# Redistribution of PSUM banks between attention score tiles and the rotating side-job banks

A Trainium2 kernel in raw Bass, reviewed for correctness before it was run.

## The reference

~~~python
import numpy as np
import jax
import jax.numpy as jnp
def _softmax(x, axis=-1):
    return jax.nn.softmax(x, axis=axis)
def _gelu(x):
    return jax.nn.gelu(x, approximate=True)
def _silu(x):
    return jax.nn.silu(x)
def _sigmoid(x):
    return jax.nn.sigmoid(x)
def _layernorm(x, axis=-1, eps=1e-05):
    m = jnp.mean(x, axis=axis, keepdims=True)
    v = jnp.var(x, axis=axis, keepdims=True)
    return (x - m) / jnp.sqrt(v + eps)
def _scatter_add(tgt, idx, src, axis=0):
    return tgt.at[idx].add(src)
def _segment_sum(src, seg, n):
    return jax.ops.segment_sum(src, seg, n)
kernel_name = 'mk_sandwich_d1_jaxref_r8_494994'
def setup_inputs(seed: int=0):
    np.random.seed(seed)
    _w = jnp.asarray
    def _L0_attn_setup():
        import jax, jax.numpy as jnp
        import numpy as np
        B, S, D = (2, 256, 128)
        H, DH = (16, 64)
        DQL, DKVL = (64, 64)
        DR = 64
        TOPK = 64
        LN_EPS = 1e-05
        ROPE_BASE = 10000.0
        def _rope_tables(seq_len, dim):
            inv_freq = 1.0 / ROPE_BASE ** (np.arange(0, dim, 2, dtype=np.float32) / dim)
            t = np.arange(seq_len, dtype=np.float32)
            freqs = np.outer(t, inv_freq)
            cos = np.concatenate([np.cos(freqs), np.cos(freqs)], -1)[:, ::2]
            sin = np.concatenate([np.sin(freqs), np.sin(freqs)], -1)[:, ::2]
            return (jnp.asarray(cos), jnp.asarray(sin))
        def _apply_rope_subspace(x, d_rope):
            s = x.shape[-2]
            cos, sin = _rope_tables(s, d_rope)
            xr, xp = (x[..., :d_rope], x[..., d_rope:])
            e, o = (xr[..., 0::2], xr[..., 1::2])
            rot = jnp.stack([e * cos - o * sin, e * sin + o * cos], axis=-1).reshape(xr.shape)
            return jnp.concatenate([rot, xp], axis=-1)
        def _reference_tuple_inner(x, w_down_q, w_down_kv, w_up_q, w_up_k, w_up_v, w_out, ln_scale, ln_bias):
            b, s, d = x.shape
            residual = x
            mu = jnp.mean(x, axis=-1, keepdims=True)
            var = jnp.mean((x - mu) ** 2, axis=-1, keepdims=True)
            h = (x - mu) * jax.lax.rsqrt(var + LN_EPS) * ln_scale + ln_bias
            c_q = h @ w_down_q.T
            c_kv = h @ w_down_kv.T
            q = (c_q @ w_up_q.T).reshape(b, s, H, DH).transpose(0, 2, 1, 3)
            k = (c_kv @ w_up_k.T).reshape(b, s, H, DH).transpose(0, 2, 1, 3)
            v = (c_kv @ w_up_v.T).reshape(b, s, H, DH).transpose(0, 2, 1, 3)
            q = _apply_rope_subspace(q, DR)
            k = _apply_rope_subspace(k, DR)
            scale = 1.0 / np.sqrt(DH).astype(np.float32)
            scores = jnp.einsum('bhqd,bhkd->bhqk', q, k) * scale
            _, indices = jax.lax.top_k(scores, min(TOPK, s))
            attn = jax.nn.softmax(scores, axis=-1)
            out = jnp.einsum('bhqk,bhkd->bhqd', attn, v)
            out = out.transpose(0, 2, 1, 3).reshape(b, s, H * DH)
            out = out @ w_out.T + residual
            return (out, indices.astype(jnp.int64))
        key = jax.random.key(seed)
        ks = jax.random.split(key, 7)
        init = lambda k, shape: jax.random.normal(k, shape, jnp.float32) * 0.02
        return {'x': jax.random.normal(ks[0], (B, S, D), jnp.float32), 'w_down_q': init(ks[1], (DQL, D)), 'w_down_kv': init(ks[2], (DKVL, D)), 'w_up_q': init(ks[3], (H * DH, DQL)), 'w_up_k': init(ks[4], (H * DH, DKVL)), 'w_up_v': init(ks[5], (H * DH, DKVL)), 'w_out': init(ks[6], (D, H * DH)), 'ln_scale': jnp.ones((D,), jnp.float32), 'ln_bias': jnp.zeros((D,), jnp.float32)}
    _L0_attn_in = _L0_attn_setup()
    def _L0_ffn_setup():
        import jax, jax.numpy as jnp
        import numpy as np
        TOP_K = 2
        key = jax.random.key(seed)
        k1, k2, k3, k4, k5 = jax.random.split(key, 5)
        B, S, D, F, E = (2, 128, 128, 256, 8)
        return {'x': jax.random.normal(k1, (B, S, D), dtype=jnp.float32), 'router_kernel_DE': jax.random.normal(k2, (D, E), dtype=jnp.float32) * 0.02, 'kernel_gating_EDF': jax.random.normal(k3, (E, D, F), dtype=jnp.float32) * 0.02, 'kernel_up_EDF': jax.random.normal(k4, (E, D, F), dtype=jnp.float32) * 0.02, 'kernel_down_EFD': jax.random.normal(k5, (E, F, D), dtype=jnp.float32) * 0.02}
    _L0_ffn_in = _L0_ffn_setup()
    _d = {'L0_attn_x': _L0_attn_in['x'], 'L0_attn_w_down_q': _L0_attn_in['w_down_q'], 'L0_attn_w_down_kv': _L0_attn_in['w_down_kv'], 'L0_attn_w_up_q': _L0_attn_in['w_up_q'], 'L0_attn_w_up_k': _L0_attn_in['w_up_k'], 'L0_attn_w_up_v': _L0_attn_in['w_up_v'], 'L0_attn_w_out': _L0_attn_in['w_out'], 'L0_attn_ln_scale': _L0_attn_in['ln_scale'], 'L0_attn_ln_bias': _L0_attn_in['ln_bias'], 'L0_ffn_router_kernel_DE': _L0_ffn_in['router_kernel_DE'], 'L0_ffn_kernel_gating_EDF': _L0_ffn_in['kernel_gating_EDF'], 'L0_ffn_kernel_up_EDF': _L0_ffn_in['kernel_up_EDF'], 'L0_ffn_kernel_down_EFD': _L0_ffn_in['kernel_down_EFD']}
    _x0 = _d['L0_attn_x']
    _d['L0_attn_x'] = jax.random.normal(jax.random.fold_in(jax.random.key(seed), 1), (4, 1024, 128), dtype=_x0.dtype)
    del _x0
    return _d
def reference(L0_attn_x, L0_attn_w_down_q, L0_attn_w_down_kv, L0_attn_w_up_q, L0_attn_w_up_k, L0_attn_w_up_v, L0_attn_w_out, L0_attn_ln_scale, L0_attn_ln_bias, L0_ffn_router_kernel_DE, L0_ffn_kernel_gating_EDF, L0_ffn_kernel_up_EDF, L0_ffn_kernel_down_EFD):
    def _L0_attn_ref(x, w_down_q, w_down_kv, w_up_q, w_up_k, w_up_v, w_out, ln_scale, ln_bias):
        import jax, jax.numpy as jnp
        import numpy as np
        B, S, D = (2, 256, 128)
        H, DH = (16, 64)
        DQL, DKVL = (64, 64)
        DR = 64
        TOPK = 64
        LN_EPS = 1e-05
        ROPE_BASE = 10000.0
        def _rope_tables(seq_len, dim):
            inv_freq = 1.0 / ROPE_BASE ** (np.arange(0, dim, 2, dtype=np.float32) / dim)
            t = np.arange(seq_len, dtype=np.float32)
            freqs = np.outer(t, inv_freq)
            cos = np.concatenate([np.cos(freqs), np.cos(freqs)], -1)[:, ::2]
            sin = np.concatenate([np.sin(freqs), np.sin(freqs)], -1)[:, ::2]
            return (jnp.asarray(cos), jnp.asarray(sin))
        def _apply_rope_subspace(x, d_rope):
            s = x.shape[-2]
            cos, sin = _rope_tables(s, d_rope)
            xr, xp = (x[..., :d_rope], x[..., d_rope:])
            e, o = (xr[..., 0::2], xr[..., 1::2])
            rot = jnp.stack([e * cos - o * sin, e * sin + o * cos], axis=-1).reshape(xr.shape)
            return jnp.concatenate([rot, xp], axis=-1)
        def _reference_tuple_inner(x, w_down_q, w_down_kv, w_up_q, w_up_k, w_up_v, w_out, ln_scale, ln_bias):
            b, s, d = x.shape
            residual = x
            mu = jnp.mean(x, axis=-1, keepdims=True)
            var = jnp.mean((x - mu) ** 2, axis=-1, keepdims=True)
            h = (x - mu) * jax.lax.rsqrt(var + LN_EPS) * ln_scale + ln_bias
            c_q = h @ w_down_q.T
            c_kv = h @ w_down_kv.T
            q = (c_q @ w_up_q.T).reshape(b, s, H, DH).transpose(0, 2, 1, 3)
            k = (c_kv @ w_up_k.T).reshape(b, s, H, DH).transpose(0, 2, 1, 3)
            v = (c_kv @ w_up_v.T).reshape(b, s, H, DH).transpose(0, 2, 1, 3)
            q = _apply_rope_subspace(q, DR)
            k = _apply_rope_subspace(k, DR)
            scale = 1.0 / np.sqrt(DH).astype(np.float32)
            scores = jnp.einsum('bhqd,bhkd->bhqk', q, k) * scale
            _, indices = jax.lax.top_k(scores, min(TOPK, s))
            attn = jax.nn.softmax(scores, axis=-1)
            out = jnp.einsum('bhqk,bhkd->bhqd', attn, v)
            out = out.transpose(0, 2, 1, 3).reshape(b, s, H * DH)
            out = out @ w_out.T + residual
            return (out, indices.astype(jnp.int64))
        return _reference_tuple_inner(x, w_down_q, w_down_kv, w_up_q, w_up_k, w_up_v, w_out, ln_scale, ln_bias)[0]
    def _L0_ffn_ref(x, router_kernel_DE, kernel_gating_EDF, kernel_up_EDF, kernel_down_EFD):
        import jax, jax.numpy as jnp
        import numpy as np
        TOP_K = 2
        E = router_kernel_DE.shape[-1]
        x = x.astype(jnp.float32)
        logits_BSE = jnp.einsum('BSD,DE->BSE', x, router_kernel_DE)
        probs_BSE = jax.nn.softmax(logits_BSE.astype(jnp.float32), axis=-1)
        weights_BSK, indices_BSK = jax.lax.top_k(probs_BSE, TOP_K)
        norm_weights_BSK = jax.nn.softmax(weights_BSK, axis=-1)
        one_hot_BSKE = jax.nn.one_hot(indices_BSK, num_classes=E, dtype=x.dtype)
        full_weights_BSE = jnp.sum(one_hot_BSKE * norm_weights_BSK[..., None], axis=2)
        gating_BSEF = jnp.einsum('BSD,EDF->BSEF', x, kernel_gating_EDF)
        act_BSEF = jax.nn.silu(gating_BSEF)
        up_BSEF = jnp.einsum('BSD,EDF->BSEF', x, kernel_up_EDF)
        fuse_BSEF = act_BSEF * up_BSEF
        down_BSED = jnp.einsum('BSEF,EFD->BSED', fuse_BSEF, kernel_down_EFD)
        out_BSD = jnp.einsum('BSED,BSE->BSD', down_BSED, full_weights_BSE)
        return out_BSD.astype(jnp.float32)
    x = L0_attn_x
    x = x + _layernorm(_L0_attn_ref(_layernorm(x, axis=-1), L0_attn_w_down_q, L0_attn_w_down_kv, L0_attn_w_up_q, L0_attn_w_up_k, L0_attn_w_up_v, L0_attn_w_out, L0_attn_ln_scale, L0_attn_ln_bias), axis=-1)
    x = x + _layernorm(_L0_ffn_ref(_layernorm(x, axis=-1), L0_ffn_router_kernel_DE, L0_ffn_kernel_gating_EDF, L0_ffn_kernel_up_EDF, L0_ffn_kernel_down_EFD), axis=-1)
    return x
_drawn_inputs = setup_inputs
def setup_inputs(seed=0):
    import zlib
    import numpy as np
    out = dict(_drawn_inputs(seed))
    spreads = {'L0_attn_ln_scale': (1.0, 0.6), 'L0_attn_ln_bias': (0.0, 0.46)}
    factors = {'L0_attn_w_down_q': 8.0,
     'L0_attn_w_down_kv': 3.359,
     'L0_attn_w_up_q': 8.0,
     'L0_attn_w_up_k': 8.0,
     'L0_attn_w_up_v': 3.452,
     'L0_attn_w_out': 3.817}
    for name, (base, spread) in spreads.items():
        noise = np.random.default_rng([zlib.crc32(name.encode()), seed]).standard_normal(out[name].shape)
        drawn = base * np.exp(spread * noise) if base else spread * noise
        out[name] = jnp.asarray(drawn.astype(out[name].dtype))
    for name, factor in factors.items():
        out[name] = (out[name] * factor).astype(out[name].dtype)
    return out
~~~

## The kernel before

This version passed the check below.

Parts that the change does not touch are left out, as marked.

~~~python
from contextlib import ExitStack
from itertools import count
import math
import numpy as np
import concourse.bass as bass
from concourse import mybir
F32 = mybir.dt.float32
F16 = mybir.dt.float16
BF16 = mybir.dt.bfloat16
U32 = mybir.dt.uint32
I32 = mybir.dt.int32
ALU = mybir.AluOpType
ACT = mybir.ActivationFunctionType
AX = mybir.AxisListType.X
P = 128
B, S, D = 4, 1024, 128
H, DH = 16, 64
E, F = 8, 256
LN_EPS = 1e-5
ROPE_BASE = 10000.0
LOWEST = -3.0e38
SCALE = 1.0 / 8.0
TILES = S // P
HALF = 512
CHUNKS = S // HALF
HALF_TILES = HALF // P
PAIRS = H // 2
STEPS = 16
FT = F // P
VW = 130
VLO = VW - DH
GROUPS = PAIRS * B
LAST = GROUPS - 1
CHOICES = 2
UNIT = 256
UNIT_ROWS = UNIT // P
EARLY = B - 1
SORTED = (CHOICES * S * EARLY + E * (UNIT - 1)) // UNIT
COLUMNS = -(-SORTED // 4) * 4
MOST_UNITS = S * EARLY // UNIT
SLOTS = E * MOST_UNITS * UNIT
ALL_SLOTS = SLOTS + (SORTED - CHOICES * MOST_UNITS) * UNIT
QUARTERS = S // UNIT
DENSE = QUARTERS * E
UNITS = SORTED + DENSE
W_SCALE = 64.0
DOWN_LAG = 2
SLOTS_IN = 8
ROWS_OUT = 4
IDS_AT_ONCE = 4
WEIGHT_PARTS = 4
PROJ = ((1, 0), (1, 1), (0, 0), (0, 1))
SCANS = 2 * TILES
SCORE_BANKS, JOB_BANKS = 3, 2
ROPE_BANK = JOB_BANKS
KEY_TILES = 2 * STEPS
LAG = 3
READY_PAIRS = 3
PROJ_STEPS = (0, 4, 8, 12)
SUM_STEPS = (2, 6, 10, 14)
LOW_ROTATED_STEPS = (3, 7, 11, 15)
DIFF_STEP = 8
ATTN_STEPS, OUT_STEPS, ADD_STEPS = (1, 5), (7, 9), (10, 14)
TURN_STEPS = (9, 1)
W_TURN_STEP, MIX_STEP, WEIGHTS_STEP = 10, 12, 9
DVE_STEPS = (4, 8, 12)
SENDING = range(14, 30)
LATE_DVE_STEPS = {GROUPS - 2: (1, 3, 5, 7, 9, 11, 13, 15), GROUPS - 1: (0, 1, 2, 4, 5, 6, 8, 9, 10, 12, 13, 14)}
OUT_TURNS = ((1, 10), (1, 12))
STAT0_AT, MEANS0_AT, DEV0_AT, INV0_AT = ((1, 14), (1, 15)), (2, 1), (2, 2), (2, 4)
AGAIN_TURNS = ((2, 10), (2, 12))
STAT1_AT, MEANS1_AT, DEV1_AT, INV1_AT = ((2, 14), (2, 15)), (3, 1), (3, 2), (3, 4)
NORM_AT = ((3, 5), (3, 7), (3, 9), (3, 11))
Z_TURNS = ((3, 12), (3, 14))
HIGH_AT = ((3, 13), (3, 15))
LOGITS_AT, ROUTER_EXP_AT = (3, 15), (4, 0)
ROUTE_AT = ((3, 15), (4, 1), (4, 10), (4, 12), (4, 14))
RANK_AT, PLACE_AT = (5, 10), (7, 10)
LOW_AT = ((5, 12), (5, 14))
def front_at(b):
    k = 4 if b == 1 else 0
    return {**{("norm", t): (k, 2 + t) for t in range(TILES)}, ("x", 0): (k, 11), ("x", 1): (k, 13),
            ("latent", 0): (k, 14), ("latent", 1): (k, 15), ("rows", 0): (6, 14)}
ROUTE, LAST_ROUTE = 10, 15
FILLS = 19
def batch_of(g):
    return g // PAIRS
def jobs_in(g, s):
    jobs = []
    if g < LAST:
        jobs += [(0, ("diff", g + 1, s)), (2, ("base", g + 1, s))]
        if s == TURN_STEPS[0]:
            jobs.append((1, ("turn", g + 1, 0)))
    if g and s == TURN_STEPS[1]:
        jobs.append((1, ("turn", g, 1)))
    if g < LAST - 1 and s in PROJ_STEPS:
        jobs.append((3, ("proj", g + 2, PROJ_STEPS.index(s))))
    for c in range(CHUNKS):
        if g and s == ATTN_STEPS[c]:
            jobs.append((3, ("attn", g - 1, c)))
        if g and s == OUT_STEPS[c]:
            jobs.append((3, ("out", g - 1, c)))
    if g < PAIRS and s in (W_TURN_STEP, MIX_STEP):
        jobs.append((3, ("wturn" if s == W_TURN_STEP else "mix", g, 0)))
    epoch, at = g // PAIRS, (g % PAIRS, s)
    if epoch < B - 1:
        jobs += [(1, (kind, epoch + 1, half)) for (kind, half), when in front_at(epoch + 1).items()
                 if when == at and kind != "norm"]
    if epoch:
        for half in range(CHUNKS):
            if at == OUT_TURNS[half]:
                jobs.append((1, ("tokens", epoch - 1, half)))
            if at == AGAIN_TURNS[half]:
                jobs.append((1, ("again", epoch - 1, half)))
            if at == Z_TURNS[half]:
                jobs.append((1, ("input", epoch - 1, half)))
        if at == LOGITS_AT:
            jobs.append((1, ("logits", epoch - 1, 0)))
        if at == RANK_AT:
            jobs.append((1, ("rank", epoch - 1, 0)))
    return sorted(jobs, key=lambda job: job[0])
FRONT_PROJ = [[("proj", n, j) for j in range(4)] for n in range(2)]
FRONT_SCANS = [[(kind, 0, m) for m in range(TILES * a, TILES * (a + 1)) for kind in ("diff", "base")] for a in range(2)]
FRONT_TURNS = [("turn", 0, a) for a in range(2)]
FRONT_JOBS = FRONT_PROJ[0] + FRONT_PROJ[1] + FRONT_SCANS[0] + FRONT_TURNS[:1] + FRONT_SCANS[1] + FRONT_TURNS[1:]
ATTENTION_JOBS = [job for g in range(GROUPS) for s in range(STEPS) for _, job in jobs_in(g, s)]
def place_jobs():
    banks, before, last, turn = {}, {}, {}, 0
    for job in FRONT_JOBS + ATTENTION_JOBS:
        if job[0] == "proj" and job[1] >= 2:
            at = ROPE_BANK
        else:
            at, turn = turn % JOB_BANKS, turn + 1
        banks[job], before[job], last[at] = at, last.get(at), job
    return banks, before
BANK_OF, BEFORE = place_jobs()
def dve_steps(g):
    return LATE_DVE_STEPS.get(g, DVE_STEPS)
def pool_steps(g):
    return tuple(s for s in range(STEPS) if s not in dve_steps(g))
def low_parts_done(g, step):
    of = pool_steps if step in pool_steps(g) else dve_steps
    return of is pool_steps, sum(len(of(k)) for k in range(g)) + of(g).index(step) + 1
def lows_rotated(n, j):
    return 2 * n if n < 2 else 4 + 4 * (n - 2) + (j + 1)
def swap_slot(n, j):
    return j if n < 2 else j % 2
def swaps_in(n, j):
    return 32 * (n + 1) if n < 2 else 32 * (2 + 2 * (n - 2) + j // 2 + 1)
def quarter_before(n, j):
    if n == 0:
        return 0
    if n == 1 or (n == 2 and j < 2):
        return 4 * (n - 1) + j + 1
    return 4 * n + j - 1
SENT = [(b, t, k) for b in range(EARLY) for t in range(TILES) for k in range(CHOICES)]
SEND_AT = [(g, s) for g in SENDING for s in (5, 15)]
SEND_AT += [(g, s) for g in (30, 31) for s in range(1, STEPS, 2)]
assert len(SEND_AT) == len(SENT)
FIRST_GATHER = 2
PE_TOKENS, PE_AGAIN, PE_INPUT, PE_LOGITS = 3, 8, 15, 18
ACT_INPUT, ACT_REXP = (15, 16), 20
DVE_RES, DVE_STAT0, DVE_MEANS0 = (3, 4), (4, 5), 6
DVE_ADD, DVE_STAT1, DVE_MEANS1, DVE_INPUT = (9, 10), (10, 11), 12, (16, 17)
NORM_ROOTS, CHOICE_ROOTS = (4, 2), 1
LAST_ROOTS = sum(NORM_ROOTS) + CHOICE_ROOTS
DVE_ROUTE = (18, 21, 22, 23, 24, 25, 26)
FINAL = ((0, range(0, 4)), (0, range(4, 8)), (1, range(0, 4)), (1, range(4, 8)), (EARLY, range(0, 4)), (EARLY, range(4, 6)),
         (2, range(0, 4)), (2, range(4, 8)), (EARLY, range(6, 8)))
WEIGHED = [j for j, (n, _) in enumerate(FINAL) if n < EARLY]
FINAL_AT = {
    "weigh": {0: 7, 1: 12, 2: 17, 3: 22, 6: 27, 7: 32},
    "sums": {0: 8, 1: 13, 2: 18, 3: 23, 6: 28, 7: 32},
    "stats": {0: 9, 1: 14, 2: 19, 3: 24, 4: 21, 5: 26, 6: 30, 7: 33, 8: 33},
    "means": {0: 10, 1: 15, 2: 20, 3: 25, 4: 22, 5: 27, 6: 31, 7: 33, 8: 33},
    "norm": {0: 20, 1: 21, 2: 30, 3: 29, 4: 31, 5: 33, 6: 33, 7: 35, 8: 34},
    "result": {0: 21, 1: 22, 2: 31, 3: 30, 7: 36, 8: 35}}
ROOTS = ((0, 1), (2, 3, 4), (5, 6), (7, 8))
ROOTS_BEHIND = {28: (0,), 41: (1,)}
SHIFTS_AT = (19, 28, 33, 34)
LAST_STEPS = (("roots", 2), ("add", 4), ("add", 5), ("roots", 3), ("add", 6))
ADDED_LAST = tuple(j for kind, j in LAST_STEPS if kind == "add")
RESULT_ORDER = (0, 1, 3, 2, 4, 5, 6, 8, 7)
LAST_FINAL = 37
def last_steps_done(kind, j):
    if (kind, j) not in LAST_STEPS:
        return LAST_ROOTS + 2 * (j + 1)
    behind = LAST_STEPS[:LAST_STEPS.index((kind, j)) + 1]
    return LAST_ROOTS + 2 * behind[0][1] + sum(2 if k == "roots" else 1 for k, _ in behind)
def done_by(step, j):
    order = sorted(FINAL_AT[step], key=lambda i: (FINAL_AT[step][i], i))
    return order.index(j) + 1
def final_steps(unit, *kinds):
    return [(kind, j) for kind in kinds for j in sorted(FINAL_AT[kind]) if FINAL_AT[kind][j] == unit - SORTED]
def root_columns(k):
    sizes = [sum(len(FINAL[j][1]) for j in group) for group in ROOTS]
    return slice(sum(sizes[:k]), sum(sizes[:k + 1]))
def part_columns(j):
    order = [i for group in ROOTS for i in group]
    first = sum(len(FINAL[i][1]) for i in order[:order.index(j)])
    return range(first, first + len(FINAL[j][1]))
def program(nc, x, w_pairs, w_out, w_down, ln_scale, ln_bias, router, w_gate, w_up, w_dn,
            rope_cos, rope_sin, identity, expert_rows, expert_ids, out):
    with ExitStack() as ctx:
        def sb(name, shape, dt=F32, where=ctx):
            return where.enter_context(nc.sbuf_tensor(name, shape, dt))
        def sem(name):
            return ctx.enter_context(nc.semaphore(name))
        slots = nc.dram_tensor("slots", (ALL_SLOTS, D), F32, kind="Internal").ap()
        clear_rows = 4 * UNIT
        x1_kept = nc.dram_tensor("x1_kept", (EARLY, P, TILES * D), F32, kind="Internal").ap()
        psum = ctx.enter_context(nc.psum_tensor("psum", [P, 8, HALF], F32))
        score_ps = [psum[:, i] for i in range(SCORE_BANKS)]
        bank = [psum[:, SCORE_BANKS + i] for i in range(JOB_BANKS + 1)]
        outacc = psum[:, 6:8]
        latent_ps = psum[:, 0:2]
        turn_ps = psum[:, 6:8]
        first_rows_ps = psum[:, 2]
        gate_ps = [psum[:, i] for i in range(2)]
        up_ps = [psum[:, 2 + i] for i in range(2)]
        zt_ps = psum[:, 4].bitcast(F16)[:, 0:2 * UNIT]
        down_ps, zt_bank = psum[:, 5], psum[:, 4]
        side_ps = [psum[:, 6 + i] for i in range(2)]
        def flat(t):
            return t.rearrange("p a n -> p (a n)")
        ident = sb("ident", [P, P])
        ident_half = sb("ident_half", [P, P], F16)
        above = sb("above", [P, P], F16)
        ones = sb("ones", [P, P], F16)
        eps = sb("eps", [P, 1])
        eps_twice = sb("eps_twice", [P, 1])
        warm = sb("warm", [P, 1])
        spare = sb("spare", [P, 16])
        minus_half = sb("minus_half", [P, 1])
        euler = sb("euler", [P, 1])
        root_var = sb("root_var", [P, TILES])
        x_sb = sb("x_sb", [P, TILES, D])
        res_sb = sb("res_sb", [P, TILES, D])
        next_sb = sb("next_sb", [P, TILES, D])
        z_sb = res_sb
        zT = next_sb[:].rearrange("p t d -> p (t d)")
        z_rows = [sb(f"z_rows{b}", [P, TILES, 2 * D], F16) for b in range(EARLY)]
        x_next_sb = sb("x_next_sb", [P, TILES, D])
        hT_later = sb("hT_later", [P, S])[:]
        c_later = sb("c_later", [P, 2 * S], F16)[:]
        oacc = [sb(f"oacc{i}", [D, S]) for i in range(2)]
        moments_x = sb("moments_x", [P, B * TILES, 2])
        rstd_x = sb("rstd_x", [P, B * TILES])
        stats = sb("stats", [P, B * TILES, 6])
        sdev = sb("sdev", [P, B * TILES])
        var_y = sb("var_y", [P, B * TILES])
        rstd_y = sb("rstd_y", [P, B * TILES])
        shift_y = sb("shift_y", [P, B * TILES])
        sdev_y = sb("sdev_y", [P, B * TILES])
# ... lines 255 to 460 left out
        FRONT_TILES = [slice(0, TILES), slice(TILES, B * TILES)]
# ... lines 462 to 660 left out
        def _(pe):
# ... lines 662 to 798 left out
            def score(g, s, i, first):
                par, h, qh, kp = g % 2, s // 8, s % 8 // 4, s % 4
                tile = 2 * s + i
                at = tile % SCORE_BANKS
                if tile >= SCORE_BANKS:
                    pe.wait_ge(probs_done, g * KEY_TILES + (tile - SCORE_BANKS + 1))
                elif not first:
                    pe.wait_ge(probs_done, g * KEY_TILES - ((KEY_TILES - 1 - at) % SCORE_BANKS))
                if i == 0 and s % 8 == 0:
                    pe.wait_ge(both_in[h], 64 * g + 64)
# ... lines 809 to 992 left out
        def _(act):
# ... lines 994 to 1072 left out
            def exponent(g, s, i):
                tile = 2 * s + i
                act.wait_ge(scores_ready, g * KEY_TILES + (tile + 1))
                act.activation(probs[s % 4][:, i, :], score_ps[tile % SCORE_BANKS], ACT.Exp,
                               scale=SCALE).then_inc(probs_done, 1)
            def deviations(k, n):
# ... lines 1079 to 1926 left out
def rope_tables():
# ... lines 1928 to 1933 left out
    return (np.ascontiguousarray(np.tile(cos, (1, 2)).T.astype(np.float32)),
            np.ascontiguousarray(np.tile(sin, (1, 2)).T.astype(np.float32)))
def kernel(**inputs):
# ... lines 1937 to 1966 left out
    for name, value in arrays.items():
        fed[f"{name}_dram"] = np.ascontiguousarray(value)
        args[name] = nc.dram_tensor(f"{name}_dram", value.shape, _mybir.dt.from_np(value.dtype), kind="ExternalInput").ap()
    out = nc.dram_tensor("out_dram", (B, S, D), _mybir.dt.float32, kind="ExternalOutput").ap()
# ... lines 1971 to 1974 left out
~~~

## The change

The kernel runs attention and a mixture-of-experts layer with hand-assigned PSUM banks. This version gives the score tiles two rotating banks instead of three and gives the side jobs (projections, scans, transposes, output products) three instead of two. The rope projections keep the bank behind the job banks, and the placement tables and score waits are derived from the same two constants. The aim is to let TensorE run further ahead on side jobs before it waits for a bank to be emptied.

~~~diff
--- before.py
+++ after.py
@@ -50,9 +50,9 @@
 IDS_AT_ONCE = 4
 WEIGHT_PARTS = 4
 PROJ = ((1, 0), (1, 1), (0, 0), (0, 1))
 SCANS = 2 * TILES
-SCORE_BANKS, JOB_BANKS = 3, 2
+SCORE_BANKS, JOB_BANKS = 2, 3
 ROPE_BANK = JOB_BANKS
 KEY_TILES = 2 * STEPS
 LAG = 3
 READY_PAIRS = 3
~~~

## The check

The check is the build for the chip, then a run in the instruction-level simulator with its race detector on. The run must end, and the outputs must be finite and agree with the reference within bounds. The ways it can end:

A. it passes
B. a data race: two accesses to the same memory (SBUF, PSUM or DRAM) that nothing orders, a PSUM bank conflict among them
C. a semaphore race: a wait that different increments can meet, or an increment or clear that is not ordered with a wait and can change what the wait sees
D. deadlock or hang: instructions wait on each other for ever, whether the build finds the cycle, the simulator stops, or the run times out
E. NaN or inf turns up in an output or on the way
F. wrong values: finite, but they differ from the reference by more than the check allows
G. a read of memory that was never written or still holds another tile's data, or an access out of bounds
H. the build refuses the kernel: no space, an operand or instruction that the hardware rules do not allow, or a check of the builder such as low-precision accumulation
I. the chip stops the program with an error

## The review, before the run

**Bank map.** `score_ps` was banks 0–2 and becomes banks 0–1. `bank` was 3, 4, 5 and becomes 2, 3, 4, 5. `ROPE_BANK = JOB_BANKS` moves from index 2 to index 3, which is still physical bank 5. `outacc` stays on 6–7. Nothing exceeds eight banks, and the only net move is physical bank 2, from score bank to job bank 0.

**Score waits.**
- Inside a group, `g * KEY_TILES + (tile - SCORE_BANKS + 1)` at tile 2 waits for one finished exponent, that of tile 0. This is right.
- Across groups, `(KEY_TILES - 1 - at) % SCORE_BANKS` gives 1 for bank 0 and 0 for bank 1. The waits are 32g-1 (tile 30) and 32g (tile 31). This is right.
- `exponent` uses the same `tile % SCORE_BANKS`, and the `probs[s % 4]` rotation does not change.

**Deadlock.** Score tile (s,0) now waits for exponent (s-1,0), where it used to wait for (s-2,1). Tile (s,1) now waits for (s-1,1). Those scores are already issued. A cycle would need ScalarE, before it finishes step s-1, to wait for a PE job placed after the scores of step s. The order of steps makes that unlikely.

**Job placement.** `place_jobs` computes `BANK_OF` and `BEFORE` from `JOB_BANKS`, so tracked jobs wait for the job that last used their bank. There are 42 front jobs. `proj(0,0)` gets bank 2, `proj(0,1)` bank 3 and `proj(0,2)` bank 4. `diff(1,0)`, the first attention job, returns to bank 2 behind `diff(0,15)`. TensorE may now run three jobs ahead. An input wait that was only implied by the two-bank rotation would be lost, and the hidden code must be trusted there.

**Fixed PSUM views.** These do not follow the constants.
- `latent_ps = psum[:, 0:2]` still overlaps only score banks.
- `turn_ps` shares 6–7 with `outacc`, as before.
- `first_rows_ps = psum[:, 2]` was on a score bank, so no front job could touch it. It now lies on `bank[0]`.

**Least trusted place: `first_rows_ps`.** The first batch's rows are absent from `FRONT_JOBS`; `front_at` creates `rows` jobs only for later batches. `BEFORE[("proj", 0, 0)]` is `None`, so the table supplies no wait for the engine that evacuates the rows.
- If the rows matmul is issued before the projections, `proj(0,0)` can write bank 2 while the rows are still being copied out. Waiting for the latent copy does not prove that the rows copy has ended.
- If it is issued later, it writes bank 2 over a projection or scan that the table thinks owns the bank. The next job there waits for the tabulated predecessor, not for the rows reader.

Only a hidden explicit wait, or engine order that happens to put the rows copy first, would close this. A dedicated score bank looks chosen precisely so that the rows could overlap the front jobs. The Trainium skill's PSUM page says that two engines on the same bank and quadrant collide even at different addresses, so disjoint columns would not help.

**Hand-over to the expert phase.** `up_ps[0]` is bank 2. It used to follow score exponents and now follows a side job. The last five placed jobs are `turn(31,1)`, two `attn` and two `out` jobs of group 30, so all three job banks end on `attn(30,1)`, `out(30,0)` and `out(30,1)`. If the first expert matmul waits for both output adds, this is covered. If not, it may be a second unordered access.

**Other checks.** Shapes, dtypes, SBUF allocation and arithmetic are unchanged. A hidden `score_ps[2]` would fail at build, but none is shown. Overwritten values would be finite, and the race detector should report the missing order before the output comparison.

Chances: A 23%, B 60%, C 2%, D 5%, E 1%, F 5%, G 1%, H 3%, I 0%.

Forecast: B

## The result

The version failed with a data race.

~~~text
PsumBankConflict: PSUM bank conflict (core 0): PE WRITE(psum) and the earlier Activation READ(psum) both use PSUM bank 2, partitions 0-31, and nothing orders them: the earlier instruction is Activation instruction #10 and engine PE is only synchronized with Activation instructions through #9. Two engines may not access one 2048-byte PSUM bank within the same 32-partition quadrant at the same time, reads included and whether or not their bytes overlap (here partitions 0-127 on Activation and 0-127 on PE): the bank is one single-ported RAM per partition and the hardware does not arbitrate. On trn2 the NEFF runs to completion and NRT reports TRAINIUM_NC_ERROR_TYPE_PSUM_COLLISION (NRT_EXEC_COMPLETED_WITH_ERR, code 1004), a colliding read can return corrupted data and a colliding Activation or DVE write is mostly dropped; measured for every pairing of a PE write, an Activation read or write and a DVE read or write in one block, clean across quadrants and across banks. Order the two with a semaphore wait, or put them on different banks. (neuron-cc's scheduler fences such pairs, in a pass concourse does not run; Tile serializes the accesses to each PSUM bank.)
Prior Instruction I-25225 : ACT Activation wait:S[rows_ready]>=1 out=[dt.float16@cv0_set:[[1040, 128], [130, 8], [1, 64]]] in=[dt.float32@psum_set+1024:[[4096, 128], [1, 512]], 0, 1, 0] func=ActivationFunctionType.Copy  update:S[cv_hi_done]++1
Current Instruction I-2277 :  PE Matmult wait:S[c_in]>=64 out=[dt.float32@psum_set+1024:[[4096, 128], [1, 512]]] in=[dt.float16@c_both10_set:[[1024, 128], [1, 512]], dt.float16@w_hi_set+128:[[2048, 128], [1, 128]]] start_tensor_calc=True stop_tensor_calc=False tile_size=(128, 128) tile_position=(0, 0) 
~~~

## The repair

A later version passed the same check. Against the failing version:

~~~diff
--- before.py
+++ after.py
@@ -209,19 +209,19 @@
         slots = nc.dram_tensor("slots", (ALL_SLOTS, D), F32, kind="Internal").ap()
         clear_rows = 4 * UNIT
         x1_kept = nc.dram_tensor("x1_kept", (EARLY, P, TILES * D), F32, kind="Internal").ap()
         psum = ctx.enter_context(nc.psum_tensor("psum", [P, 8, HALF], F32))
         score_ps = [psum[:, i] for i in range(SCORE_BANKS)]
         bank = [psum[:, SCORE_BANKS + i] for i in range(JOB_BANKS + 1)]
         outacc = psum[:, 6:8]
         latent_ps = psum[:, 0:2]
         turn_ps = psum[:, 6:8]
-        first_rows_ps = psum[:, 2]
+        first_rows_ps = psum[:, SCORE_BANKS + ROPE_BANK]
         gate_ps = [psum[:, i] for i in range(2)]
         up_ps = [psum[:, 2 + i] for i in range(2)]
         zt_ps = psum[:, 4].bitcast(F16)[:, 0:2 * UNIT]
         down_ps, zt_bank = psum[:, 5], psum[:, 4]
         side_ps = [psum[:, 6 + i] for i in range(2)]
         def flat(t):
             return t.rearrange("p a n -> p (a n)")
         ident = sb("ident", [P, P])
         ident_half = sb("ident_half", [P, P], F16)
~~~

## Why

**The fault.** The change sets `SCORE_BANKS, JOB_BANKS = 2, 3`. Two lists follow those constants: `score_ps` shrinks to PSUM banks 0 and 1, and `bank = [psum[:, SCORE_BANKS + i] for i in range(JOB_BANKS + 1)]` now starts at bank 2. A third view does not follow them: `first_rows_ps = psum[:, 2]`. Under the old constants that bank was `score_ps[2]`, and the job banks began at 3. Under the new ones it is `bank[0]`.

`place_jobs` does not know about the first rows. `FRONT_JOBS` holds only projections, scans and turns. The first placed job is `("proj", 0, 0)`, with `turn` at 0, so `at` is 0 and its physical bank is 2 + 0 = 2. Nothing has been recorded on that bank, so `BEFORE` gives it `None`. The bookkeeping supplies no wait for whoever used bank 2 earlier.

**The message.** Both access patterns start at `psum_set+1024`. At 512 fp32 elements per bank, that is bank 2, and each pattern covers 512 columns on 128 partitions.

- The earlier access is a ScalarE Copy that waits for `S[rows_ready]>=1`, reads bank 2, writes `cv0` and increments `cv_hi_done`.
- The later one is a matmul that writes bank 2 with `start_tensor_calc=True`. Its only printed wait is `S[c_in]>=64`.

The tool says that PE is synchronized with ScalarE through instruction #9, while the Copy is #10. So the waits that PE has passed by then cover ScalarE work up to the instruction just before the Copy, and not the Copy itself. The matmul may start while the Copy is still reading.

The matmul is very probably the first of `proj(0,0)`: that is the first tabulated job on bank 2, and the operand `c_both10` fits `PROJ[0] = (1, 0)`. The lines that emit it are not printed, so this last step is inferred.

**The repair.** One line changes: `first_rows_ps = psum[:, SCORE_BANKS + ROPE_BANK]`. With the new constants this is bank 2 + 3 = 5. In `place_jobs` only projections with `job[1] >= 2` go to `ROPE_BANK`, and `FRONT_JOBS` has projections for 0 and 1 only. No job in `FRONT_JOBS` is placed on bank 5, so the front projections and the rows Copy no longer share a bank.

That cures the conflict rather than hiding it: the two instructions now use different RAMs. The diff has no unrelated lines, and the 2/3 split of banks stays. Because the index is written in terms of the constants, the rows keep clear of the rotating banks if the split moves again.

**What is not settled.** The first tabulated job on bank 5 is `("proj", 2, 0)`, queued in group 0 at step 0, and it too has no predecessor in `BEFORE`. The repaired version passed with the race detector on, so something orders it behind the rows Copy. The printed lines do not show what.

A wait on `cv_hi_done` before the first projection should also order this pair, but it would hold PE until the Copy ends, and it would not cover any other reader of the rows in the lines left out. That was not run.

## On a chip

Yes: the Trainium skill's PSUM page reports that a TensorE write overlapping a ScalarE read in the same bank and quadrant raises `PSUM_COLLISION` (status 1004) and that colliding readers mostly get wrong data. Even without an exact overlap, the code lets the projection overwrite rows that the Copy has not yet read. Whether the two overlap on a given run depends on timing, and no chip run is shown.

## The review in hindsight

The forecast was right, and the deciding step was listing the PSUM views that "do not follow the constants" after working out that bank 2 was the only one to change owner. It then showed that `BEFORE[("proj", 0, 0)]` is `None`. Its first branch, "If the rows matmul is issued before the projections, `proj(0,0)` can write bank 2 while the rows are still being copied out", matches the tool's pair. So does its remark that a wait on an earlier copy does not prove that the rows copy has ended: PE was synchronized through #9 and the rows Copy was #10.

One suspicion did not hold. The hand-over paragraph offered `up_ps[0]` on bank 2 as a possible second unordered access. The repaired version keeps `up_ps` as it was and passed, so that reuse is ordered.

## What to carry to other kernels

When a constant that divides PSUM banks changes, list every view of the PSUM tensor, including those with literal indices, and write down its owner before and after. A bank that moves into a tracked rotation needs its untracked users entered in the table, ordered by a wait, or moved to a bank whose other users are then checked in the same way. An entry with no predecessor means only that the table knows of none. A wait that covers one instruction of an engine says nothing about the next one on that engine.
